# Deeper staging of the node-table stores using idle loop buffers, and earlier construction of the node-id row

A Trainium2 kernel in raw Bass, reviewed for correctness before it was run.

## The reference

~~~python
import numpy as np
import jax
import jax.numpy as jnp
def _softmax(x, axis=-1):
    return jax.nn.softmax(x, axis=axis)
def _gelu(x):
    return jax.nn.gelu(x, approximate=True)
def _silu(x):
    return jax.nn.silu(x)
def _sigmoid(x):
    return jax.nn.sigmoid(x)
def _layernorm(x, axis=-1, eps=1e-05):
    m = jnp.mean(x, axis=axis, keepdims=True)
    v = jnp.var(x, axis=axis, keepdims=True)
    return (x - m) / jnp.sqrt(v + eps)
def _scatter_add(tgt, idx, src, axis=0):
    return tgt.at[idx].add(src)
def _segment_sum(src, seg, n):
    return jax.ops.segment_sum(src, seg, n)
kernel_name = 'mk_gnn_resnorm_d1_gnn_r8_602edb'
def setup_inputs(seed: int=0):
    np.random.seed(seed)
    _w = jnp.asarray
    def _rec_inputs():
        import jax
        import jax.numpy as jnp
        _gk = jax.random.key(seed)
        x = -0.0003713 + 1 * jax.random.normal(jax.random.fold_in(_gk, 1), (6250, 128), jnp.float32)
        _s = jax.random.randint(jax.random.fold_in(_gk, 2), (50000,), 0, 6250, jnp.int32)
        _d = jax.random.randint(jax.random.fold_in(_gk, 3), (50000,), 0, 6250, jnp.int32)
        _loop = jnp.arange(6250, dtype=jnp.int32)
        src = jnp.concatenate([_s, _d, _loop])
        dst = jnp.concatenate([_d, _s, _loop])
        _o = jnp.argsort(dst, stable=True)
        src = src[_o]
        dst = dst[_o]
        edge_attr_64 = 0.000102155 + 1.00015 * jax.random.normal(jax.random.fold_in(_gk, 11), (106250, 64), jnp.float32)
        edge_weight = jax.random.uniform(jax.random.fold_in(_gk, 13), (106250,), jnp.float32, 0.0, 0.999999)
        return (x, src, dst, edge_attr_64, edge_weight)
    x, src, dst, edge_attr_64, edge_weight = _rec_inputs()
    def _L0_gnn_setup():
        import jax, jax.numpy as jnp
        import numpy as np
        N_NODES = 12500
        N_EDGES = 62500
        IN_CH = 128
        EDGE_CH = 64
        def _glorot(key, shape):
            fan_in, fan_out = (shape[0], shape[1])
            lim = (6.0 / (fan_in + fan_out)) ** 0.5
            return jax.random.uniform(key, shape, jnp.float32, -lim, lim)
        key = jax.random.key(seed)
        ks = jax.random.split(key, 14)
        x = jax.random.normal(ks[0], (N_NODES, IN_CH), jnp.float32)
        edge_index = jax.random.randint(ks[1], (2, N_EDGES), 0, N_NODES, jnp.int64)
        edge_attr = jax.random.normal(ks[2], (N_EDGES, EDGE_CH), jnp.float32)
        timestamps = jax.random.uniform(ks[3], (N_EDGES,), jnp.float32)
        We1 = _glorot(ks[4], (EDGE_CH, 2 * EDGE_CH))
        be1 = jnp.zeros((2 * EDGE_CH,), jnp.float32)
        We2 = _glorot(ks[5], (2 * EDGE_CH, IN_CH))
        be2 = jnp.zeros((IN_CH,), jnp.float32)
        Wt = _glorot(ks[6], (1, IN_CH))
        bt = jnp.zeros((IN_CH,), jnp.float32)
        Wn1 = _glorot(ks[7], (2 * IN_CH, IN_CH))
        bn1 = jnp.zeros((IN_CH,), jnp.float32)
        Wn2 = _glorot(ks[8], (IN_CH, IN_CH))
        bn2 = jnp.zeros((IN_CH,), jnp.float32)
        return {'x': x, 'edge_index': edge_index, 'edge_attr': edge_attr, 'timestamps': timestamps, 'We1': We1, 'be1': be1, 'We2': We2, 'be2': be2, 'Wt': Wt, 'bt': bt, 'Wn1': Wn1, 'bn1': bn1, 'Wn2': Wn2, 'bn2': bn2}
    _L0_gnn_all = _L0_gnn_setup()
    _L0_gnn_in = {k: v for k, v in _L0_gnn_all.items() if k in ('We1', 'be1', 'We2', 'be2', 'Wt', 'bt', 'Wn1', 'bn1', 'Wn2', 'bn2')}
    del _L0_gnn_all
    return {'x': x, 'src': src, 'dst': dst, 'edge_attr_64': edge_attr_64, 'edge_weight': edge_weight, 'L0_gnn_We1': _L0_gnn_in['We1'], 'L0_gnn_be1': _L0_gnn_in['be1'], 'L0_gnn_We2': _L0_gnn_in['We2'], 'L0_gnn_be2': _L0_gnn_in['be2'], 'L0_gnn_Wt': _L0_gnn_in['Wt'], 'L0_gnn_bt': _L0_gnn_in['bt'], 'L0_gnn_Wn1': _L0_gnn_in['Wn1'], 'L0_gnn_bn1': _L0_gnn_in['bn1'], 'L0_gnn_Wn2': _L0_gnn_in['Wn2'], 'L0_gnn_bn2': _L0_gnn_in['bn2']}
def reference(x, src, dst, edge_attr_64, edge_weight, L0_gnn_We1, L0_gnn_be1, L0_gnn_We2, L0_gnn_be2, L0_gnn_Wt, L0_gnn_bt, L0_gnn_Wn1, L0_gnn_bn1, L0_gnn_Wn2, L0_gnn_bn2):
    import jax
    import jax.numpy as jnp
    def _L0_gnn_ref(x, edge_index, edge_attr, timestamps, We1, be1, We2, be2, Wt, bt, Wn1, bn1, Wn2, bn2):
        import jax, jax.numpy as jnp
        import numpy as np
        N_NODES = 12500
        N_EDGES = 62500
        IN_CH = 128
        EDGE_CH = 64
        def _glorot(key, shape):
            fan_in, fan_out = (shape[0], shape[1])
            lim = (6.0 / (fan_in + fan_out)) ** 0.5
            return jax.random.uniform(key, shape, jnp.float32, -lim, lim)
        ts = timestamps[:, None]
        ef = jax.nn.relu(edge_attr @ We1 + be1) @ We2 + be2
        tw = jax.nn.sigmoid(ts @ Wt + bt)
        ef = ef * tw
        row, col = (edge_index[0], edge_index[1])
        combined = jnp.concatenate([x[row], ef], axis=1)
        msg = jax.nn.relu(combined @ Wn1 + bn1) @ Wn2 + bn2
        out = jax.ops.segment_sum(msg, col, num_segments=x.shape[0])
        return out + x
    edge_index = jnp.stack([src, dst])
    x = _layernorm(x + _L0_gnn_ref(x, edge_index, edge_attr_64, edge_weight, L0_gnn_We1, L0_gnn_be1, L0_gnn_We2, L0_gnn_be2, L0_gnn_Wt, L0_gnn_bt, L0_gnn_Wn1, L0_gnn_bn1, L0_gnn_Wn2, L0_gnn_bn2), axis=-1)
    return x
_drawn_inputs = setup_inputs
def setup_inputs(seed=0):
    import zlib
    import numpy as np
    out = dict(_drawn_inputs(seed))
    spreads = {'L0_gnn_be1': (0.0, 0.1),
     'L0_gnn_be2': (0.0, 0.1),
     'L0_gnn_bt': (0.0, 0.678),
     'L0_gnn_bn1': (0.0, 0.1),
     'L0_gnn_bn2': (0.0, 0.1)}
    factors = {'edge_weight': 8.0, 'L0_gnn_Wt': 7.903}
    for name, (base, spread) in spreads.items():
        noise = np.random.default_rng([zlib.crc32(name.encode()), seed]).standard_normal(out[name].shape)
        drawn = base * np.exp(spread * noise) if base else spread * noise
        out[name] = jnp.asarray(drawn.astype(out[name].dtype))
    for name, factor in factors.items():
        out[name] = (out[name] * factor).astype(out[name].dtype)
    return out
~~~

## The kernel before

This version passed the check below.

~~~python
from contextlib import ExitStack
import concourse.bass as bass
from concourse import mybir
ALU = mybir.AluOpType
ACT = mybir.ActivationFunctionType
AX_X = mybir.AxisListType.X
F32 = mybir.dt.float32
BF16 = mybir.dt.bfloat16
I32 = mybir.dt.int32
DVE_ENGINE = mybir.EngineType.DVE
PE_ENGINE = mybir.EngineType.PE
P = 128
TILES = 4
GE = TILES * P
SG = 4
SE = SG * GE
W = 64
EPS = 1e-5
NT = 125
BT = 4
XCH = 10
PARTS = 3
ORDER = [0, 2, 1, 3]
def gnn_kernel(nc, x, src, dst, edge_attr, edge_weight, We1, be1, We2, be2, Wt, bt, Wn1, bn1, Wn2, bn2, out):
    N, C = x.shape
    E, F = edge_attr.shape
    SUPERS = 1 + E // SE
    G = SUPERS * SG
    SHARED = SUPERS * SE - E
    BODY = 2 * SG
    TURNS = SUPERS // 2
    RAW = BODY - 3
    EARLY = 2
    ROWS = [P, G - P]
    NTILES = N // NT
    BLOCKS = [(t, min(BT, NTILES - t)) for t in range(0, NTILES, BT)]
    CHUNKS = NTILES // XCH
    ZERO = -(-(N + W) // len(BLOCKS))
    assert C == P and F == 64 and E % SE and SUPERS % 2 == 0 and P < G <= 2 * P
    assert N % NT == 0 and NTILES % XCH == 0 and 0 < SHARED <= GE
    table = nc.dram_tensor("node_table", (N, C), F32).ap()
    t_parts = nc.dram_tensor("t_parts", (PARTS, G, GE), BF16).ap()
    spans_dram = nc.dram_tensor("spans_dram", (G, 2), I32).ap()
    with ExitStack() as ctx:
        def sb(name, shape, dt=F32):
            return ctx.enter_context(nc.sbuf_tensor(name, shape, dt))
        def psum(name, shape):
            return ctx.enter_context(nc.psum_tensor(name, shape, F32))
        def sem(name):
            return ctx.enter_context(nc.semaphore(name))
        ident = sb("ident", [P, P])
        ones_parts = sb("ones_parts", [PARTS, P], BF16)
        node_ids = sb("node_ids", [P, N + W])
        we1 = sb("we1", [P, C])
        we2 = sb("we2", [P, C])
        wn1 = sb("wn1", [P, 2, C])
        wn2 = sb("wn2", [P, C])
        be1_c, be2_c, wt_c, bt_c = (sb(n, [P, 1]) for n in ("be1_c", "be2_c", "wt_c", "bt_c"))
        bn1_all = sb("bn1_all", [P, C])
        bn2_all = sb("bn2_all", [P, C])
        x_sb = sb("x_sb", [NT, NTILES, C])
        table_sb = sb("table_sb", [NT, 3, BT, C])
        sums = sb("sums", [P, N + W])
        counts = sb("counts", [P, N + W])
        zero_c = sb("zero_c", [P, 1])
        stats = sb("stats", [NT, NTILES, 6])
        mean_var = sb("mean_var", [NT, NTILES, 2])
        std, rstd, shift = (sb(n, [NT, NTILES]) for n in ("std", "rstd", "shift"))
        eps_c = sb("eps_c", [P, 1])
        src_rows = sb("src_rows", [P, 2, GE], I32)
        dst_rows = sb("dst_rows", [P, 2, GE], I32)
        t_split = sb("t_split", [P, 2, PARTS, GE], BF16)
        span_f = sb("span_f", [P, 2, 2])
        span_i = sb("span_i", [P, 2, 2], I32)
        src_e = sb("src_e", [P, G + BODY, TILES])
        dst_e = sb("dst_e", [P, G, TILES])
        spans = sb("spans", [1, G, 2], I32)
        widths = sb("widths", [1, G])
        widest = sb("widest", [1, SUPERS], I32)
        ea = [sb(f"ea{i}", [P, SG, TILES * F]) for i in range(2)]
        tp = [sb(f"tp{i}", [PARTS, SG, GE], BF16) for i in range(2)]
        idx = sb("idx", [P, BODY, TILES], I32)
        eaT = sb("eaT", [P, 2, 2, P])
        h1 = sb("h1", [P, 2, 2, GE // 2])
        tw = sb("tw", [P, 2, GE])
        efw = sb("efw", [P, 2, GE])
        gathered = sb("gathered", [P, BODY, GE])
        xgT = sb("xgT", [P, GE])
        pre = sb("pre", [P, 2, GE])
        h = sb("h", [P, BODY, GE])
        onehot = sb("onehot", [P, 2, TILES, W])
        onehot_more = sb("onehot_more", [P, TILES, W])
        hits = sb("hits", [P, 2, W])
        hits_more = sb("hits_more", [P, W])
        ids_f = h[:, 0:4, :].rearrange("p (a b) e -> p a b e", a=2)
        t_left = h[:, 4:6, :]
        t_rows = h[:, 6:8, :]
        xT = efw[:, :, :].rearrange("p b (t n) -> p b t n", t=BT)
        psT = psum("psT", [P, 2, P])
        psH = psum("psH", [P, 2, 512])
        psB = psum("psB", [P, GE])
        psE = psum("psE", [P, GE])
        psM = psum("psM", [P, GE])
        psA = psum("psA", [P, 512])
        psX = psum("psX", [P, 512])
        xT_banks, table_banks = [psX, psE], [psM, psA]
        y_banks = [psE, psM]
        wn1_in, weights_in, dst_in, t_in = (sem(n) for n in ("wn1_in", "weights_in", "dst_in", "t_in"))
        src_in = [sem(f"src_in{b}") for b in range(2)]
        x_in = [sem(f"x_in{i}") for i in range(CHUNKS)]
        table_out = [sem(f"table_out{i}") for i in range(3)]
        t_out, span_out, spans_in = sem("t_out"), sem("span_out"), sem("spans_in")
        ea_in = [sem(f"ea_in{i}") for i in range(2)]
        tp_in = [sem(f"tp_in{i}") for i in range(2)]
        gather_in = [sem(f"gather_in{i}") for i in range(BODY)]
        y_out = sem("y_out")
        ident_ready, ones_ready, node_ids_ready, tables_zero = (
            sem(n) for n in ("ident_ready", "ones_ready", "node_ids_ready", "tables_zero"))
        xg_ps, xgT_ready = sem("xg_ps"), sem("xgT_ready")
        xT_ps, xT_ready, table_ps, table_ready = (sem(n) for n in ("xT_ps", "xT_ready", "table_ps", "table_ready"))
        src_cast, dst_cast, dst_masked = sem("src_cast"), sem("dst_cast"), sem("dst_masked")
        ids_ps, src_e_ready, dst_e_ready = sem("ids_ps"), sem("src_e_ready"), sem("dst_e_ready")
        split_step, span_found, span_ready, spans_ready = (
            sem(n) for n in ("split_step", "span_found", "span_ready", "spans_ready"))
        idx_ready = sem("idx_ready")
        eaT_ps, eaT_ready, h1_ps, h1_ready = (sem(n) for n in ("eaT_ps", "eaT_ready", "h1_ps", "h1_ready"))
        t_ps, tw_ready, ef_ps, efw_ready = (sem(n) for n in ("t_ps", "tw_ready", "ef_ps", "efw_ready"))
        msg_ps, pre_ready, h_ready = (sem(n) for n in ("msg_ps", "pre_ready", "h_ready"))
        onehot_ready, hits_ready, counts_added = (sem(n) for n in ("onehot_ready", "hits_ready", "counts_added"))
        sum_ps, sums_added = sem("sum_ps"), sem("sums_added")
        more_onehot, more_hits, more_counted, more_sum, more_added = (
            sem(n) for n in ("more_onehot", "more_hits", "more_counted", "more_sum", "more_added"))
        y_ps, y_ready, stats_ready, moments_ready = (sem(n) for n in ("y_ps", "y_ready", "stats_ready", "moments_ready"))
        std_ready, rstd_ready, shift_ready, y_done = (sem(n) for n in ("std_ready", "rstd_ready", "shift_ready", "y_done"))
        block = ctx.enter_context(nc.Block())
        x_tiles = x.rearrange("(t n) c -> n t c", n=NT)
        out_tiles = out.rearrange("(t n) c -> n t c", n=NT)
        table_tiles = table.rearrange("(t n) c -> n t c", n=NT)
        def wait(eng, semaphore, value):
            if not (isinstance(value, int) and value <= 0):
                eng.wait_ge(semaphore, value)
        def live(i, k, lag):
            return not isinstance(i, int) or (k >= lag if i == 0 else k < lag)
        def raw(i, g):
            return isinstance(i, int) and i == 0 and 0 <= g < RAW
        def main_loop(eng, step, depth):
            for k in range(EARLY, BODY):
                step(0, k)
            with eng.Fori(1, TURNS) as i:
                for k in range(BODY):
                    step(i, k)
            for k in range(depth):
                step(TURNS, k)
        def span_of(engine, g):
            return (nc.values_load(spans[0:1, bass.ds(g, 1), 0], engines=(engine,), min_val=0, max_val=N - 1),
                    nc.values_load(spans[0:1, bass.ds(g, 1), 1], engines=(engine,), min_val=0, max_val=N - 1))
        def least_of(engine, g):
            return nc.values_load(spans[0:1, bass.ds(g, 1), 0], engines=(engine,), min_val=0, max_val=N - 1)
        def by_group(a):
            return [a[E - SE:E].rearrange("(g e) -> g e", e=GE),
                    a[0:(P - SG) * GE].rearrange("(g e) -> g e", e=GE),
                    a[(P - SG) * GE:(G - SG) * GE].rearrange("(g e) -> g e", e=GE)]
        col, row = "(c a) -> c a", "(a c) -> a c"
        loads_first = [(wn1[:, :, :], Wn1.rearrange("(a k) c -> k a c", k=P)),
                       (bn1_all[:, :], bn1.rearrange(row, a=1).to_broadcast([P, C]))]
        loads_act = [(we1[0:F, :], We1), (we1[F:2 * F, :], We1), (be1_c[:, :], be1.rearrange(col, a=1)),
                     (we2[:, :], We2)]
        loads_sp = [(bt_c[:, :], bt.rearrange(col, a=1)), (wt_c[:, :], Wt.rearrange("a c -> c a")),
                    (be2_c[:, :], be2.rearrange(col, a=1)), (wn2[:, :], Wn2),
                    (bn2_all[:, :], bn2.rearrange(row, a=1).to_broadcast([P, C]))]
        N_WEIGHTS = len(loads_act) + len(loads_sp)
        @block.sync
        def _(sp):
            def load_x(c):
                sp.dma_start(x_sb[:, c * XCH:(c + 1) * XCH, :],
                             x_tiles[:, c * XCH:(c + 1) * XCH, :]).then_inc(x_in[c], 16)
            def load_rows(tile, a, landed, parts=(0, 1, 2)):
                last, first, second = by_group(a)
                places = [(tile[0:SG, 0, :], last), (tile[SG:P, 0, :], first), (tile[0:ROWS[1], 1, :], second)]
                for n in parts:
                    sp.dma_start(*places[n]).then_inc(landed, 16)
            load_rows(src_rows, src, src_in[0], (0, 1))
            load_x(0)
            load_rows(src_rows, src, src_in[1], (2,))
            load_rows(dst_rows, dst, dst_in)
            load_x(1)
            load_rows(t_rows, edge_weight, t_in)
            load_x(2)
            for c in range(3, CHUNKS):
                load_x(c)
            for to, of in loads_sp:
                sp.dma_start(to, of).then_inc(weights_in, 16)
            def load_edges(slot, start):
                sp.dma_start(ea[slot][:, :, :],
                             edge_attr[bass.ds(start, SE), :].rearrange("(g p j) f -> p g (j f)", p=P, j=TILES))\
                    .then_inc(ea_in[slot], 16)
            def load_t(m, slot):
                sp.dma_start(tp[slot][:, :, :], t_parts[:, bass.ds(m * SG, SG), :]).then_inc(tp_in[slot], 16)
            load_edges(0, E - SE)
            def store_parts(r):
                sp.wait_ge(split_step, 6 * r + 6)
                sp.dma_start(t_parts[:, r * P:r * P + ROWS[r], :].rearrange("k g e -> g k e"),
                             t_split[0:ROWS[r], r, :, :]).then_inc(t_out, 16)
            for b, (t0, n) in enumerate(BLOCKS):
                sp.wait_ge(table_ready, b + 1)
                sp.dma_start(table_tiles[:, t0:t0 + n, :], table_sb[:, b % 3, 0:n, :])\
                    .then_inc(table_out[b % 3], 16)
                if b == 2:
                    sp.wait_ge(span_ready, 2)
                    for r in range(2):
                        sp.dma_start(spans_dram[r * P:r * P + ROWS[r], :], span_i[0:ROWS[r], r, :])\
                            .then_inc(span_out, 16)
                if b == 5:
                    sp.wait_ge(span_out, 32)
                    sp.dma_start(spans[:, :, :], spans_dram.rearrange("(a g) k -> a g k", a=1)).then_inc(spans_in, 16)
                if b == 6:
                    store_parts(0)
                if b == 9:
                    sp.wait_ge(t_out, 16)
                    load_t(0, 0)
            load_edges(1, 0)
            load_t(1, 1)
            store_parts(1)
            sp.wait_ge(t_out, 32)
            def load_super(m, slot, start):
                sp.wait_ge(eaT_ps, (m - 1) * SG)
                sp.wait_ge(t_ps, (m - 1) * SG)
                load_edges(slot, start)
                load_t(m, slot)
            with sp.Fori(1, TURNS) as i:
                load_super(i * 2, 0, i * (2 * SE) - SE)
                load_super(i * 2 + 1, 1, i * (2 * SE))
            for c in range(CHUNKS):
                sp.wait_ge(y_done, (c + 1) * XCH)
                sp.dma_start(out_tiles[:, c * XCH:(c + 1) * XCH, :],
                             x_sb[:, c * XCH:(c + 1) * XCH, :]).then_inc(y_out, 16)
            sp.wait_ge(y_out, 16 * CHUNKS)
        @block.gpsimd
        def _(pool):
            pool.memset(ident[:, :], 0.0).then_inc(ident_ready, 1)
            pool.wait_ge(ident_ready, 1)
            pool.affine_select(out=ident[:, :], in_=ident[:, :], compare_op=ALU.not_equal, fill=1.0,
                               base=0, pattern=[[-1, P]], channel_multiplier=1).then_inc(ident_ready, 1)
            pool.iota(node_ids[:, 0:P], pattern=[[1, P]], base=0, channel_multiplier=0,
                      allow_small_or_imprecise_dtypes=True).then_inc(node_ids_ready, 1)
            pool.memset(ones_parts[:, :], 1.0).then_inc(ones_ready, 1)
            pool.memset(eps_c[:, :], EPS).then_inc(ones_ready, 1)
            pool.memset(zero_c[:, :], 0.0).then_inc(ones_ready, 1)
            pool.memset(sums[:, :], 0.0).then_inc(tables_zero, 1)
            def gather_group(place, rows):
                for t in range(TILES):
                    pool.indirect_dma_start(
                        gathered[:, place, t * C:(t + 1) * C], None, rows,
                        bass.IndirectOffsetOnAxis(idx[:, place, t:t + 1], 0)).then_inc(gather_in[place], 16)
            pool.wait_ge(idx_ready, BODY)
            for place in range(BODY):
                if place == RAW:
                    for r in range(3):
                        pool.wait_ge(table_out[r], 16 * len(BLOCKS[r::3]))
                gather_group(place, x if place < RAW else table)
            with pool.Fori(1, TURNS) as i:
                for place in range(BODY):
                    g = i * BODY + place
                    pool.wait_ge(pre_ready, g - (BODY - 1))
                    pool.nop(nofuse=True)
                    pool.wait_ge(idx_ready, g + 1)
                    pool.nop(nofuse=True)
                    gather_group(place, table)
        @block.scalar
        def _(act):
            for to, of in loads_first:
                act.dma_start(to, of).then_inc(wn1_in, 16)
            for to, of in loads_act:
                act.dma_start(to, of).then_inc(weights_in, 16)
            act.wait_ge(ones_ready, 3)
            nc.scalar.activation(std[:, 0:1], zero_c[0:NT, :], ACT.Sigmoid)
            def zero_counts(b):
                at = slice(b * ZERO, min(N + W, (b + 1) * ZERO))
                nc.scalar.activation(counts[:, at], zero_c[:, :].to_broadcast([P, at.stop - at.start]), ACT.Copy)\
                    .then_inc(tables_zero, 1)
            def step(i, k):
                if live(i, k, 0) and not (isinstance(i, int) and i == TURNS):
                    g = i * BODY + k
                    act.wait_ge(eaT_ps, g + 1)
                    wait(act, h1_ps, g - 1)
                    nc.scalar.activation(eaT[:, k % 2, :, :], psT[:, :, :], ACT.Copy).then_inc(eaT_ready, 1)
                if live(i, k, 1):
                    g = i * BODY + (k - 1)
                    act.wait_ge(h1_ps, g + 1)
                    wait(act, ef_ps, g - 1)
                    nc.scalar.activation(h1[:, (k - 1) % 2, :, :], psH[:, :, 0:GE // 2], ACT.Relu,
                                         bias=be1_c[:, :]).then_inc(h1_ready, 1)
                    act.wait_ge(t_ps, g + 1)
                    wait(act, efw_ready, g - 1)
                    nc.scalar.activation(tw[:, (k - 1) % 2, :], psB[:, :], ACT.Sigmoid, bias=bt_c[:, :],
                                         scale=wt_c[:, :]).then_inc(tw_ready, 1)
                if raw(i, k - 2):
                    act.wait_ge(xg_ps, k - 1)
                    wait(act, msg_ps, k - 2)
                    nc.scalar.activation(xgT[:, :], psX[:, :], ACT.Copy).then_inc(xgT_ready, 1)
                if live(i, k, 3):
                    g = i * BODY + (k - 3)
                    act.wait_ge(pre_ready, g + 1)
                    if (k - 3) % SG == 0:
                        wait(act, sum_ps, g - SG)
                    nc.scalar.activation(h[:, (k - 3) % BODY, :], pre[:, (k - 3) % 2, :], ACT.Relu).then_inc(h_ready, 1)
            for b, (t0, n) in enumerate(BLOCKS):
                act.wait_ge(xT_ps, b + 1)
                if b >= 2:
                    act.wait_ge(table_ps, b - 1)
                nc.scalar.activation(xT[:, b % 2, 0:n, 0:NT],
                                     xT_banks[b % 2][:, :].rearrange("p (t n) -> p t n", t=BT)[:, 0:n, 0:NT],
                                     ACT.Copy).then_inc(xT_ready, 1)
                zero_counts(b)
            act.wait_ge(weights_in, 16 * N_WEIGHTS)
            for k in range(EARLY):
                step(0, k)
            act.wait_ge(split_step, 12)
            act.wait_ge(ids_ps, 4)
            main_loop(act, step, 3)
            def normalize(b):
                t0, n = BLOCKS[b]
                act.wait_ge(shift_ready, b + 1)
                for t in range(t0, t0 + n):
                    nc.scalar.activation(x_sb[:, t, :], x_sb[:, t, :], ACT.Identity, bias=shift[:, t:t + 1],
                                         scale=rstd[:, t:t + 1]).then_inc(y_done, 1)
            act.wait_ge(ones_ready, 2)
            for b, (t0, n) in enumerate(BLOCKS):
                act.wait_ge(moments_ready, (t0 + n))
                nc.scalar.activation(std[:, t0:t0 + n], mean_var[:, t0:t0 + n, 1], ACT.Sqrt,
                                     bias=eps_c[0:NT, :]).then_inc(std_ready, 1)
                if b >= 1:
                    normalize(b - 1)
            normalize(len(BLOCKS) - 1)
        @block.tensor
        def _(pe):
            def transpose_ids(a, b):
                rows = ids_f[0:ROWS[b], a, b, :].rearrange("g (p j) -> g j p", j=TILES)
                for q, j in enumerate(ORDER):
                    mm = nc.tensor.transpose(psH[:, b, q * P:q * P + ROWS[b]], rows[:, j, :],
                                             ident[0:ROWS[b], 0:ROWS[b]])
                mm.then_inc(ids_ps, 1)
            pe.wait_ge(ident_ready, 2)
            pe.wait_ge(src_cast, 1)
            transpose_ids(0, 0)
            def transpose_x(b):
                t0, n = BLOCKS[b]
                for c in range(t0 // XCH, (t0 + n - 1) // XCH + 1):
                    pe.wait_ge(x_in[c], 16)
                if b >= 2:
                    pe.wait_ge(xT_ready, b - 1)
                for q in range(n):
                    mm = nc.tensor.transpose(xT_banks[b % 2][:, q * P:q * P + NT], x_sb[:, t0 + q, :],
                                             ident[0:NT, 0:NT])
                mm.then_inc(xT_ps, 1)
            def multiply_x(b):
                t0, n = BLOCKS[b]
                pe.wait_ge(xT_ready, b + 1)
                if b >= 2:
                    pe.wait_ge(table_ready, b - 1)
                for q in range(n):
                    mm = nc.tensor.matmul(table_banks[b % 2][0:NT, q * P:(q + 1) * P], xT[:, b % 2, q, 0:NT], wn1[:, 0, :],
                                          start=True, stop=True)
                mm.then_inc(table_ps, 1)
            windows = pe.alloc_register("pe_windows")
            pe.reg_mov(windows, 0)
            def more_windows(m, g, place):
                if isinstance(m, int) and m == 0:
                    pe.wait_ge(spans_ready, 2)
                wide = nc.values_load(widest[0:1, bass.ds(m, 1)], engines=(PE_ENGINE,), min_val=0, max_val=N - 1)
                with pe.If(wide >= W):
                    wait(pe, sums_added, g)
                    for q in range(SG):
                        lo, hi = span_of(PE_ENGINE, m * SG + q)
                        with pe.If(hi - lo >= W):
                            with pe.Fori(lo + W, hi + 1, W):
                                pe.reg_add(windows, windows, 1)
                                n = pe.snap(windows, min_val=1)
                                pe.wait_ge(more_onehot, n)
                                for t in range(TILES):
                                    mm = nc.tensor.matmul(psA[:, 0:W], h[:, place + q, t * C:(t + 1) * C],
                                                          onehot_more[:, t, :], start=(t == 0), stop=(t == TILES - 1))
                                mm.then_inc(more_sum, 1)
                                pe.wait_ge(more_added, n)
            def step(i, k):
                if live(i, k, 0) and not (isinstance(i, int) and i == TURNS):
                    g = i * BODY + k
                    if k % SG == 0:
                        pe.wait_ge(ea_in[k // SG], i * 16 + 16)
                    wait(pe, eaT_ready, g)
                    for a in range(2):
                        mm = nc.tensor.transpose(psT[:, a, :], ea[k // SG][:, k % SG, a * P:(a + 1) * P], ident[:, :])
                    mm.then_inc(eaT_ps, 1)
                if live(i, k, 1):
                    g = i * BODY + (k - 1)
                    pe.wait_ge(eaT_ready, g + 1)
                    wait(pe, h1_ready, g)
                    for a in range(2):
                        mm = nc.tensor.matmul(psH[:, a, 0:GE // 2], we1[a * F:(a + 1) * F, :],
                                              eaT[a * F:(a + 1) * F, (k - 1) % 2, :, :], start=True, stop=True)
                    mm.then_inc(h1_ps, 1)
                    if (k - 1) % SG == 0:
                        pe.wait_ge(tp_in[(k - 1) // SG % 2], i * 16 + 16)
                    wait(pe, tw_ready, g)
                    nc.tensor.matmul(psB[:, :], ones_parts[:, :], tp[(k - 1) // SG % 2][:, (k - 1) % SG, :],
                                     start=True, stop=True).then_inc(t_ps, 1)
                if live(i, k, 2):
                    g = i * BODY + (k - 2)
                    pe.wait_ge(h1_ready, g + 1)
                    wait(pe, efw_ready, g)
                    nc.tensor.matmul(psE[:, :], we2[:, :], h1[:, (k - 2) % 2, :, :], start=True, stop=True)\
                        .then_inc(ef_ps, 1)
                if raw(i, k - 2):
                    place = k - 2
                    pe.wait_ge(gather_in[place], 16 * TILES)
                    wait(pe, xgT_ready, place)
                    for t in range(TILES):
                        mm = nc.tensor.transpose(psX[:, t * P:(t + 1) * P], gathered[:, place, t * C:(t + 1) * C],
                                                 ident[:, :])
                    mm.then_inc(xg_ps, 1)
                if live(i, k, 3):
                    g = i * BODY + (k - 3)
                    pe.wait_ge(efw_ready, g + 1)
                    wait(pe, pre_ready, g)
                    if raw(i, k - 3):
                        pe.wait_ge(xgT_ready, k - 2)
                    for t in range(TILES):
                        at = slice(t * P, (t + 1) * P)
                        mm = nc.tensor.matmul(psM[:, at], efw[:, (k - 3) % 2, at], wn1[:, 1, :],
                                              start=True, stop=not raw(i, k - 3))
                        if raw(i, k - 3):
                            mm = nc.tensor.matmul(psM[:, at], xgT[:, at], wn1[:, 0, :], start=False, stop=True)
                    mm.then_inc(msg_ps, 1)
                if live(i, k, 4):
                    g = i * BODY + (k - 4)
                    pe.wait_ge(h_ready, g + 1)
                    if k % SG == SG - 1:
                        more_windows(i * 2 + (k - 4) // SG, g, (k - 4) // SG % 2 * SG)
                    pe.wait_ge(onehot_ready, g + 1)
                    wait(pe, sums_added, g)
                    for t in range(TILES):
                        mm = nc.tensor.matmul(psA[:, 0:W], h[:, (k - 4) % BODY, t * C:(t + 1) * C],
                                              onehot[:, (k - 4) % 2, t, :], start=(t == 0), stop=(t == TILES - 1))
                    mm.then_inc(sum_ps, 1)
            pe.wait_ge(src_cast, 2)
            transpose_ids(0, 1)
            transpose_x(0)
            pe.wait_ge(wn1_in, 32)
            for b in range(len(BLOCKS)):
                if b + 1 < len(BLOCKS):
                    transpose_x(b + 1)
                multiply_x(b)
                if b == 3:
                    pe.wait_ge(dst_masked, 1)
                    for r in range(2):
                        pe.wait_ge(src_e_ready, r + 1)
                        transpose_ids(1, r)
                if b == len(BLOCKS) - EARLY:
                    pe.wait_ge(weights_in, 16 * N_WEIGHTS)
                    pe.wait_ge(dst_e_ready, 2)
                    pe.wait_ge(ones_ready, 1)
                if b >= len(BLOCKS) - EARLY:
                    step(0, b - (len(BLOCKS) - EARLY))
            pe.wait_ge(xT_ready, len(BLOCKS))
            pe.wait_ge(table_ready, len(BLOCKS))
            main_loop(pe, step, 4)
            pe.wait_ge(sums_added, G)
            pe.wait_ge(counts_added, G)
            for b, (t0, n) in enumerate(BLOCKS):
                if b >= 2:
                    pe.wait_ge(y_ready, b - 1)
                for q in range(n):
                    at = slice((t0 + q) * NT, (t0 + q + 1) * NT)
                    rows = y_banks[b % 2][0:NT, q * P:(q + 1) * P]
                    nc.tensor.matmul(rows, sums[:, at], wn2[:, :], start=True, stop=False)
                    mm = nc.tensor.matmul(rows, counts[:, at], bn2_all[:, :], start=False, stop=True)
                mm.then_inc(y_ps, 1)
        @block.vector
        def _(dve):
            def cast(a, rows, b, done):
                nc.vector.tensor_copy(ids_f[0:ROWS[b], a, b, :], rows[0:ROWS[b], b, :]).then_inc(done, 1)
            def spread(ids, b, ready):
                nc.vector.tensor_copy(ids[:, b * P:b * P + ROWS[b], :].rearrange("p g q -> p q g"),
                                      psH[:, b, :].rearrange("p (q g) -> p q g", q=TILES)[:, :, 0:ROWS[b]])\
                    .then_inc(ready, 1)
            def stage_indices(g, place, n):
                nc.vector.tensor_copy(idx[:, place:place + n, :], src_e[:, bass.ds(g, n), :]).then_inc(idx_ready, n)
            nc.vector.memset(src_e[:, G:G + BODY, :], 0.0)
            dve.wait_ge(src_in[0], 32)
            cast(0, src_rows, 0, src_cast)
            dve.wait_ge(ids_ps, 1)
            spread(src_e, 0, src_e_ready)
            dve.wait_ge(src_e_ready, 1)
            stage_indices(0, 0, BODY)
            dve.wait_ge(src_in[1], 16)
            cast(0, src_rows, 1, src_cast)
            dve.wait_ge(ids_ps, 2)
            spread(src_e, 1, src_e_ready)
            dve.wait_ge(dst_in, 48)
            for b in range(2):
                cast(1, dst_rows, b, dst_cast)
            dve.wait_ge(dst_cast, 2)
            def find_spans(b):
                for n, op in enumerate((ALU.min, ALU.max)):
                    nc.vector.tensor_reduce(span_f[0:ROWS[b], b, n:n + 1], ids_f[0:ROWS[b], 1, b, :], AX_X, op)\
                        .then_inc(span_found, 1)
            def split_t(s):
                b, part = s // 6, s % 6
                R = ROWS[b]
                left = t_left[0:R, b, :]
                if part > 0:
                    dve.wait_ge(split_step, s)
                if part == 0:
                    ins = nc.vector.tensor_copy(
                        left.rearrange("g (o i p) -> g o i p", o=2, i=2),
                        t_rows[0:R, b, :].rearrange("g (p i o) -> g o i p", i=2, o=2))
                elif part % 2:
                    ins = nc.vector.tensor_copy(t_split[0:R, b, part // 2, :], left)
                else:
                    ins = nc.vector.tensor_tensor(left, left, t_split[0:R, b, part // 2 - 1, :], ALU.subtract)
                ins.then_inc(split_step, 1)
            def double_ids(n):
                have = P << n
                more = min(have, N + W - have)
                if more > 0:
                    dve.wait_ge(node_ids_ready, 1 + n)
                    nc.vector.tensor_scalar(node_ids[:, have:have + more], node_ids[:, 0:more], float(have), None,
                                            ALU.add).then_inc(node_ids_ready, 1)
            dve.wait_ge(wn1_in, 32)
            for b, (t0, n) in enumerate(BLOCKS):
                dve.wait_ge(table_ps, b + 1)
                if b >= 3:
                    dve.wait_ge(table_out[b % 3], b // 3 * 16)
                nc.vector.tensor_tensor(table_sb[:, b % 3, 0:n, :],
                                        table_banks[b % 2][0:NT, 0:n * C].rearrange("p (t c) -> p t c", c=C),
                                        bn1_all[0:NT, :].rearrange("p (a c) -> p a c", a=1).to_broadcast([NT, n, C]),
                                        ALU.add).then_inc(table_ready, 1)
                if b == 0:
                    find_spans(0)
                    dve.wait_ge(span_found, 2)
                    nc.vector.memset(ids_f[0:1, 1, 0, 0:SHARED], -1.0).then_inc(dst_masked, 1)
                if b == 1:
                    find_spans(1)
                if b == 2:
                    dve.wait_ge(span_found, 4)
                    for r in range(2):
                        nc.vector.tensor_copy(span_i[0:ROWS[r], r, :], span_f[0:ROWS[r], r, :]).then_inc(span_ready, 1)
                    dve.wait_ge(t_in, 48)
                    split_t(0)
                if b >= 2:
                    split_t(b - 1)
                if b == 6:
                    for r in range(2):
                        dve.wait_ge(ids_ps, 3 + r)
                        spread(dst_e, r, dst_e_ready)
            for n in range(6):
                double_ids(n)
            dve.wait_ge(spans_in, 16)
            nc.vector.tensor_tensor(widths[:, :], spans[:, :, 1], spans[:, :, 0], ALU.subtract).then_inc(spans_ready, 1)
            dve.wait_ge(spans_ready, 1)
            nc.vector.tensor_reduce(widest[:, :], widths[:, :].rearrange("a (m g) -> a m g", g=SG), AX_X, ALU.max)\
                .then_inc(spans_ready, 1)
            doublings = next(n for n in range(16) if P << n >= N + W)
            dve.wait_ge(node_ids_ready, 1 + doublings)
            dve.wait_ge(dst_e_ready, 2)
            dve.wait_ge(weights_in, 16 * N_WEIGHTS)
            dve.wait_ge(tables_zero, 1 + len(BLOCKS))
            dve.wait_ge(spans_ready, 2)
            windows = dve.alloc_register("dve_windows")
            dve.reg_mov(windows, 0)
            def find_hits(to, lo, g):
                return nc.vector.tensor_tensor(
                    to, node_ids[:, bass.ds(lo, W)].rearrange("p (a w) -> p a w", a=1).to_broadcast([P, TILES, W]),
                    dst_e[:, bass.ds(g, 1), :].rearrange("p a t -> p (a t)").rearrange("p (t a) -> p t a", a=1)
                    .to_broadcast([P, TILES, W]), ALU.is_equal)
            def add_tiles(to, hot):
                return nc.vector.tensor_reduce(to, hot.rearrange("p t w -> p w t"), AX_X, ALU.add)
            def add_at(to, lo, what):
                at = to[:, bass.ds(lo, W)]
                return nc.vector.tensor_tensor(at, at, what, ALU.add)
            def more_windows(m, g, counted):
                wide = nc.values_load(widest[0:1, bass.ds(m, 1)], engines=(DVE_ENGINE,), min_val=0, max_val=N - 1)
                with dve.If(wide >= W):
                    wait(dve, sums_added, g)
                    wait(dve, counts_added, counted)
                    for q in range(SG):
                        lo, hi = span_of(DVE_ENGINE, m * SG + q)
                        with dve.If(hi - lo >= W):
                            with dve.Fori(lo + W, hi + 1, W) as at:
                                dve.reg_add(windows, windows, 1)
                                n = dve.snap(windows, min_val=1)
                                find_hits(onehot_more[:, :, :], at, m * SG + q).then_inc(more_onehot, 1)
                                dve.wait_ge(more_onehot, n)
                                add_tiles(hits_more[:, :], onehot_more[:, :, :]).then_inc(more_hits, 1)
                                dve.wait_ge(more_hits, n)
                                add_at(counts, at, hits_more[:, :]).then_inc(more_counted, 1)
                                dve.wait_ge(more_sum, n)
                                add_at(sums, at, psA[:, 0:W]).then_inc(more_added, 1)
                                dve.wait_ge(more_counted, n)
                                dve.wait_ge(more_added, n)
            least = {}
            def step(i, k):
                if live(i, k, 3):
                    g = i * BODY + (k - 3)
                    least[(k - 3) % BODY] = lo = least_of(DVE_ENGINE, g)
                    wait(dve, sum_ps, g - 1)
                    find_hits(onehot[:, (k - 3) % 2, :, :], lo, g).then_inc(onehot_ready, 1)
                if live(i, k, 2):
                    g = i * BODY + (k - 2)
                    dve.wait_ge(ef_ps, g + 1)
                    dve.wait_ge(tw_ready, g + 1)
                    wait(dve, msg_ps, g - 1)
                    nc.vector.scalar_tensor_tensor(efw[:, (k - 2) % 2, :], psE[:, :], be2_c[:, :], tw[:, (k - 2) % 2, :],
                                                   ALU.add, ALU.mult).then_inc(efw_ready, 1)
                if live(i, k, 3):
                    g = i * BODY + (k - 3)
                    dve.wait_ge(onehot_ready, g + 1)
                    add_tiles(hits[:, (k - 3) % 2, :], onehot[:, (k - 3) % 2, :, :]).then_inc(hits_ready, 1)
                    dve.wait_ge(msg_ps, g + 1)
                    place = (k - 3) % BODY
                    dve.wait_ge(gather_in[place], (i if k < 3 else i + 1) * (16 * TILES))
                    wait(dve, h_ready, g - 1)
                    tiled = "p (t c) -> p t c"
                    if raw(i, k - 3):
                        rest = bn1_all[:, :].rearrange("p (a c) -> p a c", a=1).to_broadcast([P, TILES, C])
                    else:
                        rest = gathered[:, place, :].rearrange(tiled, c=C)
                    nc.vector.tensor_tensor(pre[:, (k - 3) % 2, :].rearrange(tiled, c=C),
                                            psM[:, :].rearrange(tiled, c=C), rest, ALU.add).then_inc(pre_ready, 1)
                    if not (isinstance(i, int) and i == TURNS):
                        stage_indices(g + BODY, place, 1)
                    dve.wait_ge(hits_ready, g + 1)
                    wait(dve, counts_added, g)
                    add_at(counts, lo, hits[:, (k - 3) % 2, :]).then_inc(counts_added, 1)
                if live(i, k, 4):
                    g = i * BODY + (k - 4)
                    if k % SG == SG - 1:
                        last = isinstance(i, int) and i == TURNS
                        more_windows(i * 2 + (k - 4) // SG, g, G if last else g + 2)
                    lo = least_of(DVE_ENGINE, g) if k == 0 or (k - 4) % BODY not in least else least[(k - 4) % BODY]
                    dve.wait_ge(sum_ps, g + 1)
                    wait(dve, sums_added, g)
                    add_at(sums, lo, psA[:, 0:W]).then_inc(sums_added, 1)
            main_loop(dve, step, 4)
            def rescale(b):
                t0, n = BLOCKS[b]
                at = slice(t0, t0 + n)
                dve.wait_ge(std_ready, b + 1)
                nc.vector.reciprocal(rstd[:, at], std[:, at]).then_inc(rstd_ready, 1)
                dve.wait_ge(rstd_ready, b + 1)
                nc.vector.scalar_tensor_tensor(shift[:, at], mean_var[:, at, 0], -1.0, rstd[:, at], ALU.mult, ALU.mult)\
                    .then_inc(shift_ready, 1)
            for b, (t0, n) in enumerate(BLOCKS):
                rows = x_sb[:, t0:t0 + n, :]
                dve.wait_ge(y_ps, b + 1)
                nc.vector.scalar_tensor_tensor(rows, rows, 2.0,
                                               y_banks[b % 2][0:NT, 0:n * C].rearrange("p (t c) -> p t c", c=C),
                                               ALU.mult, ALU.add).then_inc(y_ready, 1)
                dve.wait_ge(y_ready, b + 1)
                for t in range(t0, t0 + n):
                    nc.vector.bn_stats(stats[:, t, :], x_sb[:, t, :]).then_inc(stats_ready, 1)
                for t in range(t0, t0 + n):
                    dve.wait_ge(stats_ready, t + 1)
                    nc.vector.bn_aggr(mean_var[:, t, :], stats[:, t, :]).then_inc(moments_ready, 1)
                if b >= 1:
                    rescale(b - 1)
            rescale(len(BLOCKS) - 1)
_INS = ['x', 'src', 'dst', 'edge_attr_64', 'edge_weight', 'L0_gnn_We1', 'L0_gnn_be1', 'L0_gnn_We2', 'L0_gnn_be2',
        'L0_gnn_Wt', 'L0_gnn_bt', 'L0_gnn_Wn1', 'L0_gnn_bn1', 'L0_gnn_Wn2', 'L0_gnn_bn2']
_OUT = ((6250, 128), 'float32')
def kernel(**inputs):
    import numpy as _np
    import concourse.bacc as _bacc
    from concourse import mybir as _mybir
    from concourse.bass_utils import run_bass_kernel_spmd as _run
    nc = _bacc.Bacc("TRN2", target_bir_lowering=False, num_devices=1)
    arrays, args = {}, []
    for name in _INS:
        a = _np.ascontiguousarray(inputs[name])
        arrays[f"in_{name}"] = a
        args.append(nc.dram_tensor(f"in_{name}", a.shape, _mybir.dt.from_np(a.dtype), kind="ExternalInput").ap())
    shape, dtype = _OUT
    args.append(nc.dram_tensor("out_y", shape, _mybir.dt.from_np(_np.dtype(dtype)), kind="ExternalOutput").ap())
    gnn_kernel(nc, *args)
    r = _run(nc, [arrays], core_ids=[0])
    return r.results[0]["out_y"]
~~~

## The change

The prologue computes `x @ Wn1[:C] + bn1` block by block and stores it to the DRAM node table. The change widens the ring of staging buffers from three to eight by borrowing memory that is idle until the main loop: three places of `gathered`, both halves of `pre`, and three slots of its own in `table_own`. The vector engine then rarely has to wait for a store before it writes the next block. The doublings that extend `node_ids` also move from the end of the prologue to its start, where the vector engine would otherwise wait for input loads.

~~~diff
--- before.py
+++ after.py
@@ -34,8 +34,9 @@
     ROWS = [P, G - P]
     NTILES = N // NT
     BLOCKS = [(t, min(BT, NTILES - t)) for t in range(0, NTILES, BT)]
     CHUNKS = NTILES // XCH
+    DOUBLINGS = next(n for n in range(16) if P << n >= N + W)
     ZERO = -(-(N + W) // len(BLOCKS))
     assert C == P and F == 64 and E % SE and SUPERS % 2 == 0 and P < G <= 2 * P
     assert N % NT == 0 and NTILES % XCH == 0 and 0 < SHARED <= GE
     table = nc.dram_tensor("node_table", (N, C), F32).ap()
@@ -58,9 +59,9 @@
         be1_c, be2_c, wt_c, bt_c = (sb(n, [P, 1]) for n in ("be1_c", "be2_c", "wt_c", "bt_c"))
         bn1_all = sb("bn1_all", [P, C])
         bn2_all = sb("bn2_all", [P, C])
         x_sb = sb("x_sb", [NT, NTILES, C])
-        table_sb = sb("table_sb", [NT, 3, BT, C])
+        table_own = sb("table_own", [NT, 3, BT * C])
         sums = sb("sums", [P, N + W])
         counts = sb("counts", [P, N + W])
         zero_c = sb("zero_c", [P, 1])
         stats = sb("stats", [NT, NTILES, 6])
@@ -94,8 +95,11 @@
         hits_more = sb("hits_more", [P, W])
         ids_f = h[:, 0:4, :].rearrange("p (a b) e -> p a b e", a=2)
         t_left = h[:, 4:6, :]
         t_rows = h[:, 6:8, :]
+        table_sb = ([gathered[0:NT, place, :] for place in range(RAW, BODY)] + [pre[0:NT, b, :] for b in range(2)]
+                    + [table_own[:, b, :] for b in range(3)])
+        TB = len(table_sb)
         xT = efw[:, :, :].rearrange("p b (t n) -> p b t n", t=BT)
         psT = psum("psT", [P, 2, P])
         psH = psum("psH", [P, 2, 512])
         psB = psum("psB", [P, GE])
@@ -107,9 +111,9 @@
         y_banks = [psE, psM]
         wn1_in, weights_in, dst_in, t_in = (sem(n) for n in ("wn1_in", "weights_in", "dst_in", "t_in"))
         src_in = [sem(f"src_in{b}") for b in range(2)]
         x_in = [sem(f"x_in{i}") for i in range(CHUNKS)]
-        table_out = [sem(f"table_out{i}") for i in range(3)]
+        table_out = [sem(f"table_out{i}") for i in range(TB)]
         t_out, span_out, spans_in = sem("t_out"), sem("span_out"), sem("spans_in")
         ea_in = [sem(f"ea_in{i}") for i in range(2)]
         tp_in = [sem(f"tp_in{i}") for i in range(2)]
         gather_in = [sem(f"gather_in{i}") for i in range(BODY)]
@@ -138,8 +142,11 @@
         table_tiles = table.rearrange("(t n) c -> n t c", n=NT)
         def wait(eng, semaphore, value):
             if not (isinstance(value, int) and value <= 0):
                 eng.wait_ge(semaphore, value)
+        def wait_table(eng):
+            for r in range(TB):
+                eng.wait_ge(table_out[r], 16 * len(BLOCKS[r::TB]))
         def live(i, k, lag):
             return not isinstance(i, int) or (k >= lag if i == 0 else k < lag)
         def raw(i, g):
             return isinstance(i, int) and i == 0 and 0 <= g < RAW
@@ -202,10 +209,10 @@
                 sp.dma_start(t_parts[:, r * P:r * P + ROWS[r], :].rearrange("k g e -> g k e"),
                              t_split[0:ROWS[r], r, :, :]).then_inc(t_out, 16)
             for b, (t0, n) in enumerate(BLOCKS):
                 sp.wait_ge(table_ready, b + 1)
-                sp.dma_start(table_tiles[:, t0:t0 + n, :], table_sb[:, b % 3, 0:n, :])\
-                    .then_inc(table_out[b % 3], 16)
+                sp.dma_start(table_tiles[:, t0:t0 + n, :], table_sb[b % TB][:, 0:n * C].rearrange("p (t c) -> p t c", c=C))\
+                    .then_inc(table_out[b % TB], 16)
                 if b == 2:
                     sp.wait_ge(span_ready, 2)
                     for r in range(2):
                         sp.dma_start(spans_dram[r * P:r * P + ROWS[r], :], span_i[0:ROWS[r], r, :])\
@@ -254,10 +261,9 @@
                         bass.IndirectOffsetOnAxis(idx[:, place, t:t + 1], 0)).then_inc(gather_in[place], 16)
             pool.wait_ge(idx_ready, BODY)
             for place in range(BODY):
                 if place == RAW:
-                    for r in range(3):
-                        pool.wait_ge(table_out[r], 16 * len(BLOCKS[r::3]))
+                    wait_table(pool)
                 gather_group(place, x if place < RAW else table)
             with pool.Fori(1, TURNS) as i:
                 for place in range(BODY):
                     g = i * BODY + place
@@ -484,8 +490,16 @@
                                       psH[:, b, :].rearrange("p (q g) -> p q g", q=TILES)[:, :, 0:ROWS[b]])\
                     .then_inc(ready, 1)
             def stage_indices(g, place, n):
                 nc.vector.tensor_copy(idx[:, place:place + n, :], src_e[:, bass.ds(g, n), :]).then_inc(idx_ready, n)
+            def double_ids(n):
+                have = P << n
+                more = min(have, N + W - have)
+                dve.wait_ge(node_ids_ready, 1 + n)
+                nc.vector.tensor_scalar(node_ids[:, have:have + more], node_ids[:, 0:more], float(have), None, ALU.add)\
+                    .then_inc(node_ids_ready, 1)
+            for n in range(DOUBLINGS - 1):
+                double_ids(n)
             nc.vector.memset(src_e[:, G:G + BODY, :], 0.0)
             dve.wait_ge(src_in[0], 32)
             cast(0, src_rows, 0, src_cast)
             dve.wait_ge(ids_ps, 1)
@@ -499,8 +513,9 @@
             dve.wait_ge(dst_in, 48)
             for b in range(2):
                 cast(1, dst_rows, b, dst_cast)
             dve.wait_ge(dst_cast, 2)
+            double_ids(DOUBLINGS - 1)
             def find_spans(b):
                 for n, op in enumerate((ALU.min, ALU.max)):
                     nc.vector.tensor_reduce(span_f[0:ROWS[b], b, n:n + 1], ids_f[0:ROWS[b], 1, b, :], AX_X, op)\
                         .then_inc(span_found, 1)
@@ -518,21 +533,14 @@
                     ins = nc.vector.tensor_copy(t_split[0:R, b, part // 2, :], left)
                 else:
                     ins = nc.vector.tensor_tensor(left, left, t_split[0:R, b, part // 2 - 1, :], ALU.subtract)
                 ins.then_inc(split_step, 1)
-            def double_ids(n):
-                have = P << n
-                more = min(have, N + W - have)
-                if more > 0:
-                    dve.wait_ge(node_ids_ready, 1 + n)
-                    nc.vector.tensor_scalar(node_ids[:, have:have + more], node_ids[:, 0:more], float(have), None,
-                                            ALU.add).then_inc(node_ids_ready, 1)
             dve.wait_ge(wn1_in, 32)
             for b, (t0, n) in enumerate(BLOCKS):
                 dve.wait_ge(table_ps, b + 1)
-                if b >= 3:
-                    dve.wait_ge(table_out[b % 3], b // 3 * 16)
-                nc.vector.tensor_tensor(table_sb[:, b % 3, 0:n, :],
+                if b >= TB:
+                    dve.wait_ge(table_out[b % TB], b // TB * 16)
+                nc.vector.tensor_tensor(table_sb[b % TB][:, 0:n * C].rearrange("p (t c) -> p t c", c=C),
                                         table_banks[b % 2][0:NT, 0:n * C].rearrange("p (t c) -> p t c", c=C),
                                         bn1_all[0:NT, :].rearrange("p (a c) -> p a c", a=1).to_broadcast([NT, n, C]),
                                         ALU.add).then_inc(table_ready, 1)
                 if b == 0:
@@ -552,17 +560,14 @@
                 if b == 6:
                     for r in range(2):
                         dve.wait_ge(ids_ps, 3 + r)
                         spread(dst_e, r, dst_e_ready)
-            for n in range(6):
-                double_ids(n)
             dve.wait_ge(spans_in, 16)
             nc.vector.tensor_tensor(widths[:, :], spans[:, :, 1], spans[:, :, 0], ALU.subtract).then_inc(spans_ready, 1)
             dve.wait_ge(spans_ready, 1)
             nc.vector.tensor_reduce(widest[:, :], widths[:, :].rearrange("a (m g) -> a m g", g=SG), AX_X, ALU.max)\
                 .then_inc(spans_ready, 1)
-            doublings = next(n for n in range(16) if P << n >= N + W)
-            dve.wait_ge(node_ids_ready, 1 + doublings)
+            dve.wait_ge(node_ids_ready, 1 + DOUBLINGS)
             dve.wait_ge(dst_e_ready, 2)
             dve.wait_ge(weights_in, 16 * N_WEIGHTS)
             dve.wait_ge(tables_zero, 1 + len(BLOCKS))
             dve.wait_ge(spans_ready, 2)
@@ -619,8 +624,10 @@
                     dve.wait_ge(msg_ps, g + 1)
                     place = (k - 3) % BODY
                     dve.wait_ge(gather_in[place], (i if k < 3 else i + 1) * (16 * TILES))
                     wait(dve, h_ready, g - 1)
+                    if isinstance(i, int) and i == 0 and k == 3:
+                        wait_table(dve)
                     tiled = "p (t c) -> p t c"
                     if raw(i, k - 3):
                         rest = bn1_all[:, :].rearrange("p (a c) -> p a c", a=1).to_broadcast([P, TILES, C])
                     else:
~~~

## The check

The check is the build for the chip, then a run in the instruction-level simulator with its race detector on. The run must end, and the outputs must be finite and agree with the reference within bounds. The ways it can end:

A. it passes
B. a data race: two accesses to the same memory (SBUF, PSUM or DRAM) that nothing orders, a PSUM bank conflict among them
C. a semaphore race: a wait that different increments can meet, or an increment or clear that is not ordered with a wait and can change what the wait sees
D. deadlock or hang: instructions wait on each other for ever, whether the build finds the cycle, the simulator stops, or the run times out
E. NaN or inf turns up in an output or on the way
F. wrong values: finite, but they differ from the reference by more than the check allows
G. a read of memory that was never written or still holds another tile's data, or an access out of bounds
H. the build refuses the kernel: no space, an operand or instruction that the hardware rules do not allow, or a check of the builder such as low-precision accumulation
I. the chip stops the program with an error

## The review, before the run

Constants: N=6250, E=106250, SE=2048, SUPERS=52, G=208, BODY=8, RAW=5, 13 blocks (twelve of 4 tiles, one of 2), TB=3+2+3=8, and DOUBLINGS=6 because 128<<6=8192 ≥ 6314.

**Ring reuse in the prologue.** Blocks 0–7 take slots 0–7, and blocks 8–12 take slots 0–4 again. For b ≥ 8 the vector engine runs `dve.wait_ge(table_out[b % TB], b // TB * 16)`, which is 16, one finished store. The second store on that semaphore is issued only after `table_ready` reaches b+1, which follows that wait. The two stores of one slot are therefore never in flight together, and 16 has one meaning.

**Final counts.** `wait_table` asks for `16 * len(BLOCKS[r::TB])`. That is 32 for r=0..4 (blocks r and r+8) and 16 for r=5..7. These equal the totals issued by SP.

**`gathered` places 5–7 (slots 0–2).** They are written by DVE, read by the SP stores, then overwritten by Pool gathers. The first gather to place 5 comes after `if place == RAW: wait_table(pool)`. Earlier gathers write only places 0–4, which the ring never touches, and the PE transposes in the raw phase read only those places. The same wait still orders the DRAM table's stores before its gathers.

**`pre` (slots 3 and 4).** This is the place that deserves the least trust, because nothing in the old loop ordered a first write of `pre` after a store. The first loop write is at step(0, 3), to `pre[0]`, and `pre[1]` follows at k=4. `wait_table(dve)` sits under `i == 0 and k == 3`, ahead of the `tensor_tensor` that writes `pre`. DVE enters `main_loop` at k=EARLY=2, so k=3 does run with a Python integer i=0. ACT reads `pre` only after `pre_ready`, which counts loop writes only. The ring increments `table_ready` instead.

**Deadlock from the new DVE wait.** SP must issue all 13 stores without needing the DVE main loop. Its waits inside the store loop are `table_ready`, `span_ready` 2, `span_out` 32, `split_step` 6 and `t_out` 16. DVE reaches `split_step` 6 at b=6, and the others come from prologue work or SP's own DMAs. DVE's waits at b=8..12 need stores 0..4. SP issues these before its b=5 and b=6 stops, needing only `span_ready`, which DVE raises at b=2 before the `t_in` wait. There is no cycle.

**`node_ids`.** Pool's iota raises `node_ids_ready` to 1 and depends on nothing from DVE. Doubling n waits for 1+n and adds one. Doublings 0–4 run first and doubling 5 after the dst casts, so the total is 7, matching `1 + DOUBLINGS`. Doubling 5 writes 4096..6313 and reads 0..2217, so there is no overlap. `double_ids` is now defined before its first use, and dropping `if more > 0` is safe because every `more` is positive.

**Lost orderings.** The old DVE waits on `table_out` for b ≥ 3 protected only the ring slots. The spans, `t_split`, the `h` aliases and the PSUM banks have their own semaphores, all unchanged. Slots 5–7 are each used once.

**Shapes.** Each slot is an AP of [125, 512], since integer indexing drops the place dimension as in the existing `gathered[:, place, :].rearrange(...)`. `[:, 0:n * C]` rearranged gives [125, n, 128] on both the DVE and DMA side. The last block has n=2.

**Uninitialised data.** Partitions 125–127 of borrowed slots are not staged, but stores read 0:NT only, and later loop writes cover all 128.

**Space and semaphores.** `table_own` has the size of the old buffer. About 85 semaphores are declared; the Trainium skill's overview page gives 256 on the core, of which some are reserved. Long runs of consecutive waits already occur on DVE.

**Numerics.** The arithmetic is the same.

Chances: A 0.92, B 0.03, C 0.01, D 0.01, E 0.005, F 0.01, G 0.005, H 0.01, I 0.00.

Forecast: A

## The result

The version passed the check.

## An earlier try

An earlier version of this change failed with a data race:

~~~text
RaceCondition: Single-core race (core 0)
WRITE(pre) without proper synchronization with prior op READ(pre) that updates table_out3 to 32, but this WRITE only waited on table_out3 >= 16. The prior op is SDMA packets on HWDGE queue of SP (qSPDynamicHW) engines 0,1,2,3,4 (#36 on engine 0).
Prior Instruction I-104 :  SP DMACopy wait:S[table_ready]>=12 out=[dt.float32@node_table_set+704000:[[128, 125], [16000, 4], [1, 128]]] in=[dt.float32@pre_set:[[1024, 125], [128, 4], [1, 128]]] queue=qSPDynamicHW mode=Copy oob_is_err=True cce_op=AluOpType.bypass single_packet=False ant_dge_precooked=True  update:S[table_out3]+=16
Current Instruction I-2658 : DVE TensorTensor wait:S[gather_in0]>=64 out=[dt.float32@pre_set:[[1024, 128], [1, 512]]] in=[dt.float32@psM_set:[[512, 128], [1, 512]], dt.float32@bn1_all_set:[[128, 128], [0, 4], [1, 128]]] op=AluOpType.add  update:S[pre_ready]++1
~~~

From that version to this one:

~~~diff
--- before.py
+++ after.py
@@ -143,6 +143,9 @@
         def wait(eng, semaphore, value):
             if not (isinstance(value, int) and value <= 0):
                 eng.wait_ge(semaphore, value)
+        def wait_table(eng):
+            for r in range(TB):
+                eng.wait_ge(table_out[r], 16 * len(BLOCKS[r::TB]))
         def live(i, k, lag):
             return not isinstance(i, int) or (k >= lag if i == 0 else k < lag)
         def raw(i, g):
@@ -259,8 +262,7 @@
             pool.wait_ge(idx_ready, BODY)
             for place in range(BODY):
                 if place == RAW:
-                    for r in range(TB):
-                        pool.wait_ge(table_out[r], 16 * len(BLOCKS[r::TB]))
+                    wait_table(pool)
                 gather_group(place, x if place < RAW else table)
             with pool.Fori(1, TURNS) as i:
                 for place in range(BODY):
@@ -623,6 +625,8 @@
                     place = (k - 3) % BODY
                     dve.wait_ge(gather_in[place], (i if k < 3 else i + 1) * (16 * TILES))
                     wait(dve, h_ready, g - 1)
+                    if isinstance(i, int) and i == 0 and k == 3:
+                        wait_table(dve)
                     tiled = "p (t c) -> p t c"
                     if raw(i, k - 3):
                         rest = bn1_all[:, :].rearrange("p (a c) -> p a c", a=1).to_broadcast([P, TILES, C])
~~~

## Which parts matter

Each of these was run through the same check:

- the change without its part at lines 556 to 623 (from `for n in range(6):`) of the kernel before: failed with a data race ("RaceCondition: Single-core race (core 0) / READ(node_ids) without proper synchronization with prior op WRITE(node_ids) which is DVE instruction #49, but this READ is only synchronized with DVE instructions through #46. / Prior Instruction I-2624 : DVE TensorScalarPtr wait:S[node_ids_ready]>=1 out=[dt.float32@node_ids_set+128:[[6314, 128], [1, 128]]] in=[dt.float32@node_ids_set:[[6314, 128], [1, 128]], 128] op0=AluOpType.add reverse0=False op1=AluOpType.bypass reverse1=False apply_transpose=False is_tensor_scalar_addr=False is_scalar_tensor_tensor=False i")

## Why

The change holds because every borrowed buffer gets an owner and a hand-over. The riskiest is `pre`.

**`pre` as ring slots 3 and 4.** DVE writes block 11 into slot 3, since 11 % 8 = 3, and SP stores it to the table. The main loop first writes `pre[:, 0, :]` in `step(0, 3)`. That write is ordered after the store by `if isinstance(i, int) and i == 0 and k == 3:` followed by `wait_table(dve)`. The helper asks 32 of `table_out[3]`, because blocks 3 and 11 both use the slot.

The earlier try decides this point. Without the wait, the tool reported `this WRITE only waited on table_out3 >= 16`, while the store brings the count to 32. The store's offset 704000 is tile 44 × 16000, which is block 11, and its wait `S[table_ready]>=12` agrees. The writer reads `bn1_all` and waits on `gather_in0`, so it is the raw group at place 0.

DVE already had the 16 from its own reuse wait, `dve.wait_ge(table_out[b % TB], b // TB * 16)`. That wait proves only that block 3 has left.

Pool's wait could not help. It stands at `if place == RAW:`, after the gathers of places 0 to 4, so `gather_in[0]` can reach 64 without any table store being finished. By the code `wait_table` covers `pre[:, 1, :]` with block 12 too. The printed report names only slot 3.

**`gathered` places 5 to 7.** They serve blocks 0 to 2 and 8 to 10. Pool calls `wait_table(pool)` before it gathers into place 5, and both the earlier try and this version have that wait. A version without it was not run. By the code, gathers could then overwrite bytes that a store is still reading, and could read table rows not yet stored.

**Ring reuse.** Blocks 8 to 12 reuse slots 0 to 4, and each waits for 16 on that slot's own semaphore. The second store of a slot waits for `table_ready` of the second write, so two stores never share one count in flight.

**`node_ids`.** Each doubling waits for `1 + n` and raises the count by one, so each one sees its predecessor finished. The Trainium skill's "VectorE: DVE Perf Modes" says that order on the same engine does not make a read after a write safe, so these waits are needed.

The run without lines 556 to 623 restored `for n in range(6):` after the table while keeping the early doublings. The count then already stood at 7, every wait of the second pass was met at once, and a read of `node_ids` was not ordered after the rewrite. The code has 48 compute instructions on DVE before that loop, which fits the report's `#49` being the repeated first doubling if waits are not numbered.

That left-out part also contains `wait_table(dve)`. The run therefore does not test that wait separately; the earlier try does.

**Progress.** SP issues all 13 stores needing only prologue work from DVE, so the new DVE wait closes no cycle. The run ended.

The evidence does not settle whether waiting for all eight semaphores is needed rather than slots 3 and 4 alone (not run). It also does not show whether the wider ring or the moved doublings save time.

## On a chip

The simulator pass gives no timing for a chip. The moved doublings are fp32 SBUF-to-SBUF `tensor_scalar` operations that may now run beside Pool's early memsets, and the Trainium skill's "SBUF — State Buffer" says that of a Vector operation in a two-port mode and a GpSimd operation, the one that starts second waits until the first has finished. The ordering itself rests on completion semaphores waited to their full counts in the code; no chip run is shown.

## The review in hindsight

The review was right, and the deciding step was under `pre`: it picked this as the place of least trust, saw that "nothing in the old loop ordered a first write of `pre` after a store", and found `wait_table(dve)` ahead of that write. The earlier try failed at exactly that write, with the wait absent.

It also checked that `step(0, 3)` really runs with a Python integer `i`, starting from `EARLY = 2`. Without that, the guarded wait might never have been emitted. The final counts of 32 and 16 per slot were worked out, and the tool's report confirms the 32 for slot 3.

The `node_ids` total of 7 was counted with each doubling running once. That is the property the left-out run broke.

## What to carry to other kernels

When a staging ring borrows buffers from a later phase, look for the first write of each borrowed buffer by each engine in that phase, and check that this engine itself waits for the last transfer out, not just the one before the reuse. A wait on another engine covers what follows it there and what that later work releases; work released before the wait carries no order from it. When a chain of counted steps is moved, remove the old copy: a second pass meets the counts left by the first, and its waits do not order its own steps.
